# A change to a kernel

A Trainium2 kernel in Tile. Each change is traced through the code before it is run; then its result is given, and at the end why.

## The inputs

From the reference program:

~~~python
kernel_name = 'mk_adaln_attn_ffn_d1_seqx_r4_ac83b5'
~~~

The reference program's inputs, by name, type and shape:

~~~text
x: float32 [2, 1024, 256]
cond_8: float32 [2, 8]
L0_cond_W_base: float32 [256, 256]
L0_cond_b_base: float32 [256]
L0_cond_As: float32 [8, 16, 256]
L0_cond_Bs: float32 [8, 256, 16]
L0_attn_in_proj_w: float32 [1024, 256]
L0_attn_out_proj_w: float32 [256, 512]
L0_attn_conv_w_f: float32 [512, 4]
L0_attn_conv_b_f: float32 [512]
L0_attn_x_proj_w_f: float32 [48, 512]
L0_attn_dt_proj_w_f: float32 [512, 16]
L0_attn_dt_proj_b_f: float32 [512]
L0_attn_A_log_f: float32 [512, 16]
L0_attn_D_f: float32 [512]
L0_attn_conv_w_r: float32 [512, 4]
L0_attn_conv_b_r: float32 [512]
L0_attn_x_proj_w_r: float32 [48, 512]
L0_attn_dt_proj_w_r: float32 [512, 16]
L0_attn_dt_proj_b_r: float32 [512]
L0_attn_A_log_r: float32 [512, 16]
L0_attn_D_r: float32 [512]
L0_cond2_weight: float32 [8, 256, 256]
L0_cond2_mask: float32 [256, 256]
L0_cond2_bias: float32 [256]
L0_ffn_Wg: float32 [256, 8]
L0_ffn_bg: float32 [8]
L0_ffn_W1: float32 [8, 256, 1024]
L0_ffn_W2: float32 [8, 1024, 256]
L0_ffn_W3: float32 [8, 256, 1024]
~~~

## The kernel

This version passes the check below. Parts that the changes do not touch are left out, as marked.

~~~python
from contextlib import ExitStack
from functools import partial
import concourse.bass as bass
import concourse.tile as tile
from concourse import mybir
from concourse.bass import ds, ts
from concourse.masks import make_identity, make_upper_triangular
from concourse._compat import with_exitstack
F32 = mybir.dt.float32
BF16 = mybir.dt.bfloat16
I32 = mybir.dt.int32
AF = mybir.ActivationFunctionType
ALU = mybir.AluOpType
AX = mybir.AxisListType
PSUM = bass.MemoryType.PSUM
P = 128
B, L, DM = 2, 1024, 256
NT = B * L
DI, NS, DTR, DC = 512, 16, 16, 4
NE, HF = 8, 1024
TC = 512
KD = DM // P
KI = DI // P
KH = HF // P
NCH = L // TC
PADX = DC - 1
QW = 32
NI = P // QW
NG = NS // NI
NQ = DI // QW
LORA_SCALE = 2.0
NTC = NT // TC
NTT = NT // P
NBLK = 2 * NTT + NE - 1
FIRST = 8
WBUFS = 3
ROW_B, ROW_C, ROW_DT, XROWS = 0, 32, 64, 80
# ... lines 38 to 61 left out
):
    nc = tc.nc
    const = ctx.enter_context(tc.tile_pool(name="const", bufs=1))
    ident = const.tile([P, P], F32, name="ident")
    make_identity(nc, ident)
    xT = const.tile([P, KD, NT], F32, name="xT")
    xT_src = xT_in.rearrange("(k p) t -> p k t", p=P)
    wbotT = const.tile([P, B, KD, DM], F32, name="wbotT")
    c2_bias_sb = const.tile([P, KD], F32, name="c2_bias_sb")
    moe_dram = ctx.enter_context(tc.tile_pool(name="moe_dram", bufs=1, space=bass.MemoryType.DRAM))
    yrows = moe_dram.tile([NT + P, DM], F32, name="yrows")
    xrows = moe_dram.tile([NT + P, DM], F32, name="xrows")
    xrows0 = moe_dram.tile([L, DM], F32, name="xrows0")
    in_eff = const.tile([P, B, KD, 2 * DI], F32, name="in_eff")
    xp = const.tile([P, KI, L + 2 * PADX], F32, name="xp")
    wg_sb = const.tile([P, KD, NE], F32, name="wg_sb")
    bg_sb = const.tile([P, NE], F32, name="bg_sb")
    logits = const.tile([P, NTT, NE], F32, name="logits")
    consumed = const.tile([P, NE], F32, name="consumed")
    eid = const.tile([P, WBUFS + NBLK], F32, name="eid")
    ctl = const.tile([P, 2, NBLK], I32, name="ctl")
    pair = ctx.enter_context(tc.tile_pool(name="pair", bufs=2))
    small = ctx.enter_context(tc.tile_pool(name="small", bufs=2))
    mamba = ExitStack()
    dram = mamba.enter_context(tc.tile_pool(name="dram", bufs=2, space=bass.MemoryType.DRAM))
    mconst = mamba.enter_context(tc.tile_pool(name="mconst", bufs=1))
    in_bias = mconst.tile([P, 2 * KI], F32, name="in_bias")
    dirs = []
    for tag, (conv_w, conv_b, xprojT, dtprojT, dt_b, a_log, d_skip) in (("f", dir_f), ("r", dir_r)):
        dirs.append(
            dict(
                conv_w=mconst.tile([P, KI, DC], F32, name=f"conv_w_{tag}"),
                conv_b=mconst.tile([P, KI], F32, name=f"conv_b_{tag}"),
                xprojT=mconst.tile([P, KI, XROWS], F32, name=f"xprojT_{tag}"),
                dtprojT=mconst.tile([XROWS, DI], F32, name=f"dtprojT_{tag}"),
                dt_b=mconst.tile([P, KI], F32, name=f"dt_b_{tag}"),
                a=mconst.tile([P, NQ, NG], F32, name=f"a_{tag}"),
                d=mconst.tile([P, KI], F32, name=f"d_{tag}"),
                ddiag=mconst.tile([P, KI, P], F32, name=f"ddiag_{tag}"),
            )
        )
    def load_dir(rev):
        conv_w, conv_b, xprojT, dtprojT, dt_b, a_log, d_skip = (dir_f, dir_r)[rev]
        w = dirs[rev]
        nc.scalar.dma_start(w["conv_w"], conv_w.rearrange("(k p) c -> p k c", p=P))
        nc.scalar.dma_start(w["conv_b"], conv_b)
# ... lines 108 to 114 left out
        nc.scalar.dma_start(w["d"], d_skip)
    def ready_dir(rev):
        w = dirs[rev]
        nc.scalar.activation(w["a"], w["a"], AF.Exp)
        nc.gpsimd.tensor_scalar(w["a"], w["a"], -1.0, None, ALU.mult)
        for d in range(KI):
            nc.gpsimd.tensor_scalar(w["ddiag"][:, d, :], ident, w["d"][:, d : d + 1], None, ALU.mult)
    cdiag = mconst.tile([P, KI, DC, P], F32, name="cdiag")
    def conv_diagonals(rev, d):
        for k in range(DC):
            nc.gpsimd.tensor_scalar(
                cdiag[:, d, k, :], ident, dirs[rev]["conv_w"][:, d, k : k + 1], None, ALU.mult
            )
    with (
        tc.tile_pool(name="fold_sb", bufs=1) as fsb,
        tc.tile_pool(name="c2", bufs=1) as c2,
        tc.tile_pool(name="fold_ps", bufs=2, space=PSUM) as fps,
    ):
        w_baseT_sb = fsb.tile([P, KD, DM], F32, name="w_baseT_sb")
        asT_sb = fsb.tile([P, KD, P], F32, name="asT_sb")
        bsT_sb = fsb.tile([P, DM], F32, name="bsT_sb")
        crow_sb = fsb.tile([P, B], F32, name="crow_sb")
        b_base_sb = fsb.tile([P, KD], F32, name="b_base_sb")
        in_projT_sb = fsb.tile([P, KD, 2 * DI], F32, name="in_projT_sb")
# ... lines 139 to 152 left out
        as_ps = fps.tile([P, DM], F32, tag="w", name="as_ps")
        for k in range(KD):
            nc.tensor.transpose(as_ps[:, ts(k, P)], asT_sb[:, k, :], ident)
        as_sb = fsb.tile([P, DM], F32, name="as_sb")
        nc.vector.tensor_copy(as_sb, as_ps)
        bsT_w = fsb.tile([P, B, DM], F32, name="bsT_w")
        w_eff = fsb.tile([P, B, KD, DM], F32, name="w_eff")
        def effective(b):
# ... lines 161 to 163 left out
            for m in range(KD):
                pw = fps.tile([P, DM], F32, tag="w", name=f"pw_{b}_{m}")
                for k in range(KD):
                    cols = ts(k, P)
                    nc.tensor.matmul(
                        pw[:, cols], bsT_w[:, b, ts(m, P)], as_sb[:, cols], start=True, stop=False
                    )
                    nc.tensor.matmul(
                        pw[:, cols], w_baseT_sb[:, k, ts(m, P)], ident, start=False, stop=True
                    )
                nc.vector.tensor_copy(w_eff[:, b, m, :], pw)
        def effective_in(b, n):
            for k in range(KD):
                pe = fps.tile([P, DI], F32, tag="e", name=f"pe_{b}_{k}_{n}")
                for m in range(KD):
                    nc.tensor.matmul(
                        pe,
                        w_eff[:, b, m, ts(k, P)],
                        in_projT_sb[:, m, ts(n, DI)],
                        start=(m == 0),
                        stop=(m == KD - 1),
                    )
                nc.vector.tensor_copy(in_eff[:, b, k, ts(n, DI)], pe)
        def bias_in(n):
            pib = fps.tile([P, KI], F32, tag="w", name=f"pib_{n}")
            for m in range(KI):
                for k in range(KD):
                    nc.tensor.matmul(
                        pib[:, m : m + 1],
                        in_projT_sb[:, k, ds(n * DI + m * P, P)],
                        b_base_sb[:, k : k + 1],
                        start=(k == 0),
                        stop=(k == KD - 1),
                    )
            nc.vector.tensor_copy(in_bias[:, ts(n, KI)], pib)
# ... lines 199 to 207 left out
        c2_w_sb = c2.tile([P, NE, KD, DM], F32, name="c2_w_sb")
        c2_m_sb = c2.tile([P, KD, DM], F32, name="c2_m_sb")
        y_sb = c2.tile([P, B * NE], F32, name="y_sb")
# ... lines 211 to 217 left out
        for b in range(B):
            wb = wbotT[:, b]
            for g in range(NE):
                y_bg = y_sb[:, b * NE + g : b * NE + g + 1]
                if g == 0:
                    nc.vector.tensor_scalar(wb, c2_w_sb[:, g], y_bg, None, ALU.mult)
                else:
                    nc.vector.scalar_tensor_tensor(wb, c2_w_sb[:, g], y_bg, wb, ALU.mult, ALU.add)
# ... lines 226 to 228 left out
    out_projT_sb = mconst.tile([P, KI, DM], F32, name="out_projT_sb")
# ... lines 230 to 240 left out
    fold = mconst.tile([P, QW], F32, name="fold")
# ... lines 242 to 245 left out
    hpool = mamba.enter_context(tc.tile_pool(name="hpool", bufs=4, **own))
    ring = mamba.enter_context(tc.tile_pool(name="ring", bufs=3, **own))
    ps_b = mamba.enter_context(tc.tile_pool(name="ps_b", bufs=1, space=PSUM, **own))
    ps_a = mamba.enter_context(tc.tile_pool(name="ps_a", bufs=2, space=PSUM, **own))
    ps_y = mamba.enter_context(tc.tile_pool(name="ps_y", bufs=1, space=PSUM, **own))
    ps_m = mamba.enter_context(tc.tile_pool(name="ps_m", bufs=1, space=PSUM, **own))
    order = []
    for b in range(B):
        order += [(b, 0, c) for c in range(NCH)] + [(b, 1, c) for c in reversed(range(NCH))]
    nblk = len(order)
    total = nblk * NQ
    starting = True
    turn_no = [0]
    def bank(name):
        turn_no[0] += 1
        if starting and turn_no[0] % 3:
            return ps_a.tile([P, TC], F32, tag="da", name=name)
        return ps_m.tile([P, TC], F32, tag="mm", name=name)
    nc.gpsimd.memset(xp[:, :, 0:PADX], 0.0)
    nc.gpsimd.memset(xp[:, :, PADX + L : L + 2 * PADX], 0.0)
    def project(ps, b, m, cols):
        for k in range(KD):
            nc.tensor.matmul(
                ps, in_eff[:, b, k, ts(m, P)], xT[:, k, cols], start=(k == 0), stop=(k == KD - 1)
            )
    def step(product, act=(), hold=1, vector=(), pool=(), then=()):
        return dict(
            product=product,
            act=list(act),
            hold=hold,
            vector=list(vector),
            pool=list(pool),
            then=list(then),
        )
    def step_in(b, c, m):
        box = {}
        def product():
            box["ps"] = bank(f"px_{b}_{c}_{m}")
            project(box["ps"], b, m, ds(b * L + c * TC, TC))
        def evict():
            nc.scalar.activation(
                xp[:, m, ds(PADX + c * TC, TC)],
                box["ps"],
                AF.Identity,
                bias=in_bias[:, m : m + 1],
            )
        return step(product, [evict])
    szs = {}
    def step_gate(i, m):
        b, rev, c = order[i]
        box = {}
        def product():
            if m == 0:
                szs[i] = pair.tile([P, KI, TC], F32, tag="sz", name=f"sz_{i}")
            box["ps"] = bank(f"pz_{i}_{m}")
            project(box["ps"], b, KI + m, ds(b * L + c * TC, TC))
        def evict():
            nc.scalar.activation(
                szs[i][:, m, :], box["ps"], AF.Identity, bias=in_bias[:, KI + m : KI + m + 1]
            )
        return step(product, [evict])
    blocks = {}
    def steps_prepare(i):
        b, rev, c = order[i]
        w = dirs[rev]
        nm = f"{b}_{rev}_{c}"
        blk = blocks[i] = {}
        blk["xc"] = xc = pair.tile([P, KI, TC], F32, tag="xc", name=f"xc_{nm}")
        out = []
        def conv(d):
            box = {}
            def product():
                box["ps"] = bank(f"pcv_{nm}_{d}")
                for k in range(DC):
                    off = c * TC + (2 * PADX - k if rev else k)
                    nc.tensor.matmul(
                        box["ps"],
                        cdiag[:, d, k, :],
                        xp[:, d, ds(off, TC)],
                        start=(k == 0),
                        stop=(k == DC - 1),
                    )
            def evict():
                done = nc.scalar.activation(
                    xc[:, d, :],
                    box["ps"],
                    AF.Silu if starting else AF.Identity,
                    bias=w["conv_b"][:, d : d + 1],
                )
                if starting and d == KI - 1:
                    exp_and_log_after(done)
            return step(product, [evict])
        def exp_and_log_after(done):
            with tc.issue_after(done.ins):
                nc.scalar.preload_act_table_set("natural_log_exp_and_others")
        def silus():
            if rev:
                nc.scalar.activation(szs[i], szs[i], AF.Silu)
            exp_and_log_after(nc.scalar.activation(xc, xc, AF.Silu))
        def x_proj():
            box = {}
            def product():
                box["ps"] = bank(f"pd_{nm}")
                for k in range(KI):
                    nc.tensor.matmul(
                        box["ps"][0:XROWS, :],
                        w["xprojT"][:, k, :],
                        xc[:, k, :],
                        start=(k == 0),
                        stop=(k == KI - 1),
                    )
            def evict():
                blk["xdbl"] = small.tile([XROWS, TC], F32, tag="xdbl", name=f"xdbl_{nm}")
                nc.scalar.copy(blk["xdbl"], box["ps"][0:XROWS, :])
            def write_c():
                blk["crow"] = dram.tile([NI, NG * TC], F32, tag="crow", name=f"crow_{nm}")
                nc.sync.dma_start(
                    blk["crow"].rearrange("i (s t) -> (i s) t", s=NG),
                    blk["xdbl"][ROW_C : ROW_C + NS, :],
                )
            def read_c(s):
                if s == 0:
                    blk["c4"] = pair.tile([P, NG, TC], F32, tag="c4", name=f"c4_{nm}")
                nc.sync.dma_start(
                    blk["c4"][:, s, :],
                    blk["crow"][:, ts(s, TC)].unsqueeze(1).to_broadcast([NI, QW, TC]),
                )
            reads = [partial(read_c, s) for s in range(NG)]
            return step(product, [evict], then=[write_c, None, *reads])
        def delta(d):
            box = {}
            def product():
                box["ps"] = bank(f"pt_{nm}_{d}")
                nc.tensor.matmul(
                    box["ps"],
                    w["dtprojT"][ROW_DT : ROW_DT + DTR, ts(d, P)],
                    blk["xdbl"][ROW_DT : ROW_DT + DTR, :],
                    start=True,
                    stop=True,
                )
                if d == 0:
                    blk["rows"] = dram.tile([2, DI, TC], F32, tag="rows", name=f"rows_{nm}")
            def tile_(tag):
                box[tag] = small.tile([P, TC], F32, tag=tag, name=f"{tag}_{nm}_{d}")
                return box[tag]
            bias = w["dt_b"][:, d : d + 1]
            adder = nc.vector if starting and d < 2 else nc.gpsimd
            def evict1():
                nc.scalar.activation(tile_("dt"), box["ps"], AF.Relu, bias=bias)
            def evict2():
                nc.scalar.activation(tile_("ev"), box["ps"], AF.Abs, bias=bias)
            def act1():
                nc.scalar.activation(box["ev"], box["ev"], AF.Exp, scale=-1.0)
            def act2():
                nc.scalar.activation(tile_("u"), box["ev"], AF.Identity, bias=1.0)
            def act3():
                nc.scalar.activation(tile_("av"), box["u"], AF.Ln)
            def act4():
                nc.scalar.activation(box["u"], box["u"], AF.Identity, bias=-1.0)
            def add1():
                adder.tensor_tensor(box["ev"], box["ev"], box["u"], ALU.subtract)
            def add2():
                adder.tensor_tensor(box["av"], box["av"], box["ev"], ALU.add)
            def add3():
                adder.tensor_tensor(box["dt"], box["dt"], box["av"], ALU.add)
            def add4():
                adder.tensor_tensor(box["u"], box["dt"], xc[:, d, :], ALU.mult)
            def write1():
                nc.sync.dma_start(blk["rows"][0, ts(d, P), :], box["dt"])
            def write2():
                blk["wrote"] = nc.sync.dma_start(blk["rows"][1, ts(d, P), :], box["u"])
                blk["written"] = d + 1
            return step(
                product,
                [evict1, evict2, act1, act2, act3, act4],
                hold=2,
                pool=[add1, add2, add3, add4],
                then=[write1, write2],
            )
        out += [conv(d) for d in range(KI)]
        if i + 1 < nblk and order[i + 1][1] != rev:
            out[-1]["pool"] += [partial(conv_diagonals, 1 - rev, d) for d in range(KI)]
        if not starting:
            out[-1]["act"].append(silus)
            out[-1]["hold"] = 2
        out.append(x_proj())
        out += [delta(d) for d in range(KI)]
        return out
    def step_out(i, m):
        b, rev, c = order[i]
        box = {}
        def product():
            assert (i, KI - 1) in taken
            box["ps"] = bank(f"po_{i}_{m}")
            for k in range(KI):
                nc.tensor.matmul(
                    box["ps"],
                    out_projT_sb[:, k, ts(m, P)],
                    ysums[c][:, k, :],
                    start=(k == 0),
                    stop=(k == KI - 1),
                )
        def evict():
            x_m = xT[:, m, ds(b * L + c * TC, TC)]
            nc.vector.tensor_tensor(x_m, x_m, box["ps"], ALU.add)
        return step(product, hold=0, vector=[evict])
    taken = set()
    states, ysums, hbs, spreads, das, quads = {}, {}, {}, {}, {}, {}
    def broadcast_b(i):
        b4 = blocks[i]["b4"] = ps_b.tile([P, NG, TC], F32, tag="b4", name=f"b4_{i}")
        for s in range(NG):
            nc.tensor.matmul(
                b4[:, s, :],
                sel[:, s].rearrange("n i c -> n (i c)"),
                blocks[i]["xdbl"][ROW_B : ROW_B + NS, :],
                start=True,
                stop=True,
            )
    def spread(j):
        i, g = divmod(j, NQ)
        rows = blocks[i]["rows"]
        assert blocks[i].get("written", 0) > g // NI, (i, g)
        out = []
        for w, tag in enumerate(("dt4", "dtx4")):
            t = ring.tile([P, TC], F32, tag=tag, name=f"{tag}_{j}")
            nc.sync.dma_start(
                t, rows[w, ts(g, QW), :].unsqueeze(0).to_broadcast([NI, QW, TC])
            )
            out.append(t)
        spreads[j] = out
    def decay(j, s):
        if j >= total:
            return
        i, g = divmod(j, NQ)
        da = das[j, s] = ps_a.tile([P, TC], F32, tag="da", name=f"da_{j}_{s}")
        a = dirs[order[i][1]]["a"]
        nc.scalar.activation(da, spreads[j][0], AF.Exp, scale=a[:, g, s : s + 1])
    def inject(j):
        i, g = divmod(j, NQ)
        b, rev, c = order[i]
        if i % NCH == 0 and g == 0:
            states[b, rev] = small.tile([P, NQ, NG], F32, tag="state", name=f"state_{i}")
        hb = hbs[j] = hpool.tile([P, NG, TC], F32, tag="hb", name=f"hb_{j}")
        nc.vector.tensor_tensor(
            hb,
            spreads[j][1].unsqueeze(1).to_broadcast([P, NG, TC]),
            blocks[i]["b4"],
            ALU.mult,
        )
    def scan(j, s):
        i, g = divmod(j, NQ)
        b, rev, c = order[i]
        turned = -1 if rev else 1
        h_s = hbs[j][:, s, ::turned]
        nc.vector.tensor_tensor_scan(
            h_s,
            das.pop((j, s))[:, ::turned],
            h_s,
            0.0 if i % NCH == 0 else states[b, rev][:, g, s : s + 1],
            ALU.mult,
            ALU.add,
        )
    def readout(j):
        i, g = divmod(j, NQ)
        b, rev, c = order[i]
        hb = hbs[j]
        if i % NCH != NCH - 1:
            nc.gpsimd.tensor_copy(states[b, rev][:, g, :], hb[:, :, 0 if rev else TC - 1])
        if j + 1 < total:
            nc.gpsimd.tensor_tensor(hb, hb, blocks[i]["c4"], ALU.mult)
            return
        for s in range(NG):
            eng = nc.vector if s == NG - 1 else nc.gpsimd
            eng.tensor_tensor(hb[:, s, :], hb[:, s, :], blocks[i]["c4"][:, s, :], ALU.mult)
    def add_states(group):
        i, g = divmod(group[0], NQ)
        b, rev, c = order[i]
        d = g // NI
        w, xc = dirs[rev], blocks[i]["xc"]
        if g % NI == 0:
            yp = quads[i] = ps_y.tile([P, TC], F32, tag="yp", name=f"yp_{i}_{d}")
            nc.tensor.matmul(
                yp, w["ddiag"][:, d, :], xc[:, d, :], start=True, stop=False, skip_group_check=True
            )
            if rev:
                nc.tensor.matmul(
                    yp, ident, ysums[c][:, d, :], start=False, stop=False, skip_group_check=True
                )
        yp = quads[i]
        for s in range(NG):
            for j in group:
                q = j % NI
                nc.tensor.matmul(
# ... lines 539 to 543 left out
                    tile_position=(0, q * QW),
                    skip_group_check=True,
                )
        for j in group:
            del hbs[j]
    def take(i, d):
        b, rev, c = order[i]
        if not rev and d == 0:
            ysums[c] = pair.tile([P, KI, TC], F32, tag="ysum", name=f"ysum_{i}")
        yp, ysum = quads[i], ysums[c]
        taken.add((i, d))
        if rev:
            nc.vector.tensor_tensor(ysum[:, d, :], szs[i][:, d, :], yp, ALU.mult)
        else:
            nc.scalar.copy(ysum[:, d, :], yp)
    outs, b_left = {}, []
    def last_out(m, ks):
        if m not in outs:
            if m == 0:
                outs[m] = ps_m.tile([P, TC], F32, tag="mm", name="po_last_0")
            else:
                b_left.append(ps_b.tile([P, NG, TC], F32, tag="b4", name="b_left"))
# ... lines 566 to 574 left out
    XT = in_eff[:, 0, :, 0:TC]
    xr = in_eff[:, 0, :, TC : 2 * TC].rearrange("p h (q m) -> p h q m", m=DM)
    NQC = TC // P
    NT0 = L // P
    def rows_product(px, t, m):
        for k in range(KD):
            nc.tensor.matmul(
                px,
                wbotT[:, t * TC // L, k, ts(m, P)],
                xT[:, k, ts(t, TC)],
                start=(k == 0),
                stop=(k == KD - 1),
            )
    def rows_evict(px, m):
        nc.scalar.activation(XT[:, m, :], px, AF.Identity, bias=c2_bias_sb[:, m : m + 1])
    def rows_sum(t, m):
        acc = xT[:, m, ts(t, TC)]
        nc.gpsimd.tensor_tensor(acc, acc, XT[:, m, :], ALU.add)
    def logits_product(plog):
        for q in range(NQC):
            for k in range(KD):
                nc.tensor.matmul(
                    plog[:, q, :],
                    XT[:, k, ts(q, P)],
                    wg_sb[:, k, :],
                    start=(k == 0),
                    stop=(k == KD - 1),
                )
    def logits_evict(plog, t):
        nc.vector.tensor_tensor(
            logits[:, ts(t, NQC), :], plog, bg_sb.unsqueeze(1).to_broadcast([P, NQC, NE]), ALU.add
        )
    def turn_rows(pt, h):
        for q in range(2):
            for k in range(KD):
                nc.tensor.transpose(pt[:, q, ts(k, P)], XT[:, k, ts(2 * h + q, P)], ident)
    def turn_evict(pt, h):
        nc.scalar.copy(xr[:, h], pt)
    def write_rows(t, h, eng):
        for dest in (xrows, xrows0)[: 2 if t < NCH else 1]:
            eng.dma_start(
                dest[ds(t * TC + h * 2 * P, 2 * P), :].rearrange("(q p) m -> p q m", p=P), xr[:, h]
            )
    def steps_rows(t):
        def banked(shape, product, evict, nm):
            box = {}
            def start():
                n = 1
                for k in shape[1:]:
                    n *= k
                ps = bank(nm)[:, 0:n]
                if len(shape) == 3:
                    ps = ps.rearrange("p (a b) -> p a b", a=shape[1])
                box["ps"] = ps
                product(ps)
            return start, lambda: evict(box["ps"])
        out = []
        for m in range(KD):
# ... lines 633 to 635 left out
            sums = [partial(rows_sum, t, k) for k in range(KD)] if m == KD - 1 else []
            out.append(step(start, [evict], pool=sums))
        start, evict = banked([P, NQC, NE], logits_product, partial(logits_evict, t=t), f"plog_{t}")
        out.append(step(start, hold=0, vector=[evict]))
        for h in range(2):
            start, evict = banked(
                [P, 2, DM], partial(turn_rows, h=h), partial(turn_evict, h=h), f"pxr_{t}_{h}"
            )
            out.append(step(start, [evict], then=[partial(write_rows, t, h, nc.sync)]))
        return out
    col = const.tile([P, P], F32, name="col")
    col128 = const.tile([P, NBLK], F32, name="col128")
    rank = const.tile([P, NE], F32, name="rank")
    place = const.tile([P, 3], F32, name="place")
    tilenum = const.tile([P, NTT], F32, name="tilenum")
    ones = const.tile([P, P], BF16, name="ones")
    earlier = const.tile([P, P], BF16, name="earlier")
    def routing_constants():
        def iota(t, pattern, base=0, per_partition=0):
            nc.gpsimd.iota(
                t,
                pattern=pattern,
                base=base,
                channel_multiplier=per_partition,
                allow_small_or_imprecise_dtypes=True,
            )
        iota(col, [[1, P]])
# ... lines 663 to 666 left out
        iota(place[:, 1:2], [[0, 1]], base=NT + P, per_partition=1)
        nc.gpsimd.memset(place[:, 2:3], 0.0)
        make_upper_triangular(nc, earlier, val=1.0, diag=False)
        nc.gpsimd.memset(ones, 1.0)
        nc.gpsimd.tensor_tensor(earlier, earlier, ones, ALU.subtract)
        nc.gpsimd.memset(eid[:, 0:WBUFS], -1.0)
    gates_of, index_of = {}, {}
    def routing(ph, f32, bf16, hoff):
# ... lines 675 to 677 left out
        V = nc.vector
        E = nc.gpsimd if ph == 0 else V
        G = [P, nt, NE]
        def tiles(flat_, **sizes):
            names = " ".join(sizes)
            return flat_.rearrange(f"p ({names}) -> p {names}", **sizes)
# ... lines 684 to 689 left out
        seg = tiles(f32(NE * nt), e=NE, t=nt)
        nc.gpsimd.memset(seg, 1.0)
        nc.gpsimd.memset(seg[:, :, 0:1], 0.0)
        rank_b = rank.unsqueeze(1).to_broadcast(G)
        def argmax(i, logit):
            top, hot = tops[:, i], hots[:, i]
            return [
                lambda: V.tensor_reduce(top, logit, AX.X, ALU.max),
                lambda: V.tensor_tensor(
                    hot, logit, top.unsqueeze(2).to_broadcast(G), ALU.is_equal
                ),
                lambda: V.tensor_tensor(hot, hot, rank_b, ALU.mult),
                lambda: V.tensor_reduce(win, hot, AX.X, ALU.max),
                lambda: V.tensor_tensor(hot, rank_b, win.unsqueeze(2).to_broadcast(G), ALU.is_equal),
            ]
# ... lines 705 to 718 left out
        ]
        r["exp"] = [lambda: nc.scalar.activation(g2, g2, AF.Exp)]
        r["denominator"] = [lambda: E.tensor_scalar(g1, g2, 1.0, None, ALU.add)]
        r["inverse"] = [lambda: nc.vector.reciprocal(g1, g1)]
        vals = tiles(bf16(5 * n2), c=5, n=n2)
        rest = f32(n2)
        flat = gates.rearrange("p i t -> p (i t)")
        def number(i):
            return lambda: E.tensor_copy(vals[:, 0, ts(i, nt)], tilenum[:, 0:nt])
# ... lines 728 to 752 left out
        box = {}
        def rank_product(ps):
            box["rank"] = ps[:, 0 : npairs + NE]
            pr = ps[:, 0:npairs]
            nc.tensor.matmul(
                pr, ones, cum.rearrange("p e t -> p (e t)"), start=True, stop=False
            )
            nc.tensor.matmul(
                pr, earlier, picked.rearrange("p e t -> p (e t)"), start=False, stop=True
            )
            nc.tensor.matmul(
                ps[:, npairs : npairs + NE], ones, cum[:, :, nt - 1], start=True, stop=True
            )
        r["rank"] = rank_product
        r["rank_out"] = [lambda: nc.scalar.copy(ranked, box["rank"])]
        K = nt
# ... lines 769 to 771 left out
        FB = [P, NE, K]
# ... lines 773 to 793 left out
        ET = [P, NE, nt]
        r["places"] = [lambda: V.tensor_tensor(starts, ends, per, ALU.subtract)]
        if ph == 0:
            r["places"] += [
                lambda: V.tensor_scalar(lo, starts, float(nb), float(P), ALU.min, ALU.mult),
                lambda: V.tensor_scalar(hi, ends, float(nb), float(P), ALU.min, ALU.mult),
                lambda: V.tensor_tensor(consumed, hi, lo, ALU.subtract),
                lambda: V.tensor_scalar(lo, starts, float(P), None, ALU.mult),
            ]
        else:
            r["places"] += [
                lambda: V.tensor_scalar(lo, starts, float(P), None, ALU.mult),
                lambda: V.tensor_tensor(lo, lo, consumed, ALU.subtract),
            ]
# ... lines 808 to 823 left out
        OK = [P, n2, nb + 1]
# ... lines 825 to 842 left out
        after = tiles(f32(nb * NE), k=nb, e=NE)
        AB = [P, nb, NE]
        cols = ds(WBUFS + j0, nb)
        r["experts"] = [
# ... lines 847 to 852 left out
            lambda: V.tensor_reduce(eid[:, cols], after, AX.X, ALU.add),
            lambda: V.tensor_scalar(eid[:, cols], eid[:, cols], float(NE - 1), None, ALU.min),
            lambda: V.tensor_copy(ctl[:, 0, ds(j0, nb)], eid[:, cols]),
            lambda: V.tensor_tensor(
# ... lines 857 to 860 left out
        PARTS = 4
        HV = [P, n2 // PARTS, 5, nb]
        def values(part):
            return lambda: E.tensor_tensor(
                hv[:, part],
                hot[:, part].unsqueeze(2).to_broadcast(HV),
                vals[:, :, part].rearrange("p c n -> p n c").unsqueeze(3).to_broadcast(HV),
                ALU.mult,
            )
        r["values"] = [values(ts(k, n2 // PARTS)) for k in range(PARTS)]
        def places_hot(i):
            if ph == 0:
                return [
                    partial(
# ... lines 875 to 877 left out
                        off[:, i * nt + k : i * nt + k + 1],
                        None,
                        ALU.is_equal,
                    )
                    for k in range(nt)
                ]
            HO = [P, nt, P]
# ... lines 885 to 895 left out
        def slots_product(ps):
            box["slots"] = ps[:, 0 : 5 * nb]
            for n in range(n2):
                nc.tensor.matmul(
                    box["slots"],
                    hoff[n // nt][:, n % nt, :],
                    hv[:, n].rearrange("p c k -> p (c k)"),
                    start=(n == 0),
                    stop=(n == n2 - 1),
                )
        r["slots"] = slots_product
        r["slots_out"] = [lambda: nc.scalar.copy(slots, box["slots"])]
        gate = gates_of[ph] = const.tile([P, nb], F32, name=f"gate_{ph}")
        index = index_of[ph] = const.tile([P, nb], I32, name=f"index_{ph}")
# ... lines 910 to 925 left out
    def slot_of(j):
        ph = int(j >= FIRST)
        return ph, j - ph * FIRST
    def gather(j, xg):
        ph, k = slot_of(j)
        nc.gpsimd.indirect_dma_start(
            out=xg,
            out_offset=None,
            in_=xrows if ph else xrows0,
            in_offset=bass.IndirectOffsetOnAxis(ap=index_of[ph][:, k : k + 1], axis=0),
        )
# ... lines 937 to 946 left out
    def load_first(part):
        if not first_expert:
            first_expert.append(nc.sync.value_load(ctl[0:1, 0, 0:1], min_val=0, max_val=NE - 1))
        e = ds(first_expert[0], 1)
        w1_sb, w3_sb, w2_sb = wbufs[0]
# ... lines 952 to 961 left out
    def load_weights(j):
        if j < WBUFS:
            wbufs.append(
                (
                    pair.tile([P, KD, HF], F32, tag="sz", name=f"w1_{j}"),
                    pair.tile([P, KD, HF], F32, tag="xc", name=f"w3_{j}"),
                    pair.tile([P, KH, DM], F32, tag="c4", name=f"w2_{j}"),
# ... lines 969 to 978 left out
    with tc.high_priority():
        last = []
        for st in [step_in(0, 0, m) for m in range(KI)] + steps_prepare(0):
            st["product"]()
            for f in st["act"] + st["pool"]:
                f()
            if st["pool"]:
                for f in st["then"]:
                    f()
            else:
                last += [f for f in st["then"] if f]
            if blocks[0].get("written") == 2 and last:
                with tc.issue_after(blocks[0]["wrote"].ins):
                    for f in last:
# ... lines 993 to 996 left out
    def background(i):
        b, rev, c = order[i]
        new = [k for k in range(1, nblk) if order[k][0] != order[k - 1][0]]
        first = [step_in(0, 1, m) for m in range(KI)] if i == 0 else []
        out = [step_out(i - 1, m) for m in range(KD)] if i and order[i - 1][1] else []
        between = []
        if i + 1 in new:
            between += [step_in(b + 1, 1, m) for m in range(KI)]
        if i + 2 in new:
            between += [step_in(b + 1, 0, m) for m in range(KI)]
        if i + 2 < nblk and order[i + 2][1]:
            between += [step_gate(i + 2, m) for m in range(KI)]
        if i + 1 == nblk:
            return t00[2:] + out + [rank_step] + t11 + [None, slot_step]
        *conv, x_proj, d0, d1, d2, d3 = steps_prepare(i + 1)
        assert len(conv) == KI
        deltas = [d0, d1, d2, d3]
        tail = []
        if i + 3 == nblk:
            tail = t01[:2]
        elif i + 2 == nblk:
            between, tail = t01[2:] + t00[:1], t00[1:2]
        rest = [None, x_proj]
        for st in deltas:
            rest += [st, between.pop(0) if between else None]
        return first + conv[:2] + out + conv[2:] + rest + between + tail
    t01, t00, t11 = (steps_rows(t) for t in (1, 0, NCH + 1))
    extra = {}
    def beside(i, g, **what):
        at = extra.setdefault(i * NQ + g, dict(sp=[], act=[], vector=[], pool=[]))
        for k, fs in what.items():
            at[k] += fs
    beside(5, 0, pool=[routing_constants])
    r0 = {}
    def route_first():
        slots = [
            small.tile([P, TC], F32, tag=tag, name=f"route_{tag}") for tag in ("dt", "ev", "u")
        ]
        free = [0] * len(slots)
        def f32(n):
            k = next(k for k in range(len(slots)) if free[k] + n <= TC)
            free[k] += n
            return slots[k][:, free[k] - n : free[k]]
        half = small.tile([P, 2 * TC], BF16, tag="av", name="route_av")
        used = [0]
        def bf16(n):
            used[0] += n
            assert used[0] <= 2 * TC
            return half[:, used[0] - n : used[0]]
        hoff = [
            small.tile([P, NT0, P], BF16, tag=tag, name=f"hoff_0_{tag}") for tag in ("dt", "ev")
        ]
        r0.update(routing(0, f32, bf16, hoff))
        r0["xg"] = small.tile([P, 2, DM], F32, tag="u", name="xg_first")
        halves = small.tile([P, 2, DM], F32, tag="av", name="zeros")
        nc.gpsimd.memset(halves[:, 0, :], 0.0)
        r0["zeros"] = halves[:, 0, :]
        r0["xs"] = halves[:, 1, :].rearrange("p (k t) -> p k t", k=KD)
    def zero(t0, n):
        nc.sync.dma_start(
            yrows[ds(t0 * P, n * P), :].rearrange("(t p) m -> p t m", p=P),
            r0["zeros"].unsqueeze(1).to_broadcast([P, n, DM]),
        )
    def zero_spare():
        nc.sync.dma_start(xrows[NT : NT + P, :], r0["zeros"])
        zero(NTT, 1)
    def run(*keys):
        def f():
            for k in keys:
                for g in r0[k]:
                    g()
        return [f]
    def run_rank():
        return r0["rank"](bank("prank"))
    def run_slots():
        return r0["slots"](bank("pslot"))
    rank_step = step(run_rank, run("rank_out"))
    slot_step = step(run_slots, run("slots_out"))
    last_block = nblk - 1
    for k in range(4):
        beside(last_block, 1 + k, sp=[partial(zero, k * NTT // 4, NTT // 4)])
    beside(last_block, 5, sp=[zero_spare])
    beside(last_block, 0, act=[route_first])
    beside(last_block, 1, vector=run("first"))
    beside(last_block, 2, vector=run("second"))
    beside(last_block, 3, vector=run("picked", "cum"))
    beside(last_block, 4, act=run("exp"))
    beside(last_block, 5, pool=run("denominator"))
    beside(last_block, 6, vector=run("inverse", "counts", "ends"))
    beside(last_block, 7, vector=run("places"), pool=run("gates"))
    beside(last_block, 8, vector=run("blocks"))
    beside(last_block, 9, vector=run("experts"), pool=run("hot_0"))
    beside(last_block, 10, pool=run("hot_1", "values"))
    beside(last_block, 13, pool=run("index") + [lambda: gather(0, r0["xg"][:, 0, :])])
    beside(last_block, 14, pool=[lambda: gather(1, r0["xg"][:, 1, :])])
    for k in range(4):
        beside(last_block, 11 + k, sp=[partial(load_first, k)])
    beside(last_block, 14, sp=[lambda: load_weights(1)])
    traced = nc.cur_bb.bb.instructions
    pinned = {}
    def pin(start):
        no_sync = mybir.DependencyInfo(
            mybir.DependencyClass.NoSync, mybir.DependencyReason.DATA
        )
        for ins in traced[start:]:
            if ins.engine in pinned:
                tc.add_manual_dep(ins, pinned[ins.engine], no_sync, reason="in order")
            pinned[ins.engine] = ins.name
    AHEAD = 2
    ACT_CAP, POOL_CAP = 4, 2
    steps, held = [], 0
    act_q, pool_q, vec_q, takes, sp_q = [], [], [], {}, {}
    def begin(st):
        nonlocal held
        st["product"]()
        held = st["hold"] + len(st["vector"])
        for k, f in enumerate(st["act"]):
            act_q.append((f, k < st["hold"], st if k == len(st["act"]) - 1 else None))
        vec_q.extend(st["vector"])
    def after_act(j, st):
        if st["pool"]:
            pool_q.extend((f, st if k == len(st["pool"]) - 1 else None) for k, f in enumerate(st["pool"]))
        else:
            after_pool(j, st)
    def after_pool(j, st):
        for k, f in enumerate(st["then"]):
            if f:
                sp_q.setdefault(j + (1 if st["pool"] else 1 + k), []).append(f)
    mark = len(traced)
    broadcast_b(0)
    for j in range(AHEAD):
        spread(j)
    decay(0, 0)
    decay(0, 1)
    pin(mark)
    for j in range(total):
        mark = len(traced)
        i, g = divmod(j, NQ)
        if g == 0:
            steps += background(i)
        for f in sp_q.pop(j, ()):
            f()
        if j + AHEAD < total:
            spread(j + AHEAD)
        more = extra.pop(j, dict(sp=[], act=[], vector=[], pool=[]))
        for f in more["sp"]:
            f()
        inject(j)
        acts = []
        if ("act", j) in takes:
            acts.append((takes.pop(("act", j)), False, None))
        while act_q and len(acts) < ACT_CAP:
            acts.append(act_q.pop(0))
        for f, frees, st in acts:
            f()
            held -= frees
            if st:
                after_act(j, st)
        for f in more["act"]:
            f()
        if g == NQ - 1 and i + 1 < nblk:
            broadcast_b(i + 1)
        if steps and not held:
            st = steps.pop(0)
            if st:
                begin(st)
        if j and g % 2 == 0:
            add_states((j - 2, j - 1))
            i0, g0 = divmod(j - 2, NQ)
            if g0 % NI == NI - 2:
                rev0 = order[i0][1]
                takes["vec" if rev0 else "act", j + 1 if rev0 else j + 2] = partial(
                    take, i0, g0 // NI
                )
        if j + KD >= total:
            last_out(j + KD - total, range(KI - 1))
        for s in range(NG):
            scan(j, s)
            decay(j + (s + 2) // NG, (s + 2) % NG)
            if s == 1 and ("vec", j) in takes:
                takes.pop(("vec", j))()
            elif s == NG - 2:
                for f in more["vector"]:
                    f()
            elif s == NG - 1 and vec_q:
                vec_q.pop(0)()
                held -= 1
        for f, st in [pool_q.pop(0) for _ in range(min(POOL_CAP, len(pool_q)))]:
            f()
            if st:
                after_pool(j, st)
        for f in more["pool"]:
            f()
        readout(j)
        pin(mark)
    assert not (steps or act_q or pool_q or vec_q or sp_q or extra or takes)
    NH = HF // TC
    def hidden(j, n, xs, pa, pb, h):
        w1_sb, w3_sb, _ = wbufs[j % WBUFS]
        for w_sb, ps in ((w1_sb, pa), (w3_sb, pb)):
            for k in range(KD):
                nc.tensor.matmul(
                    ps, xs[:, k, :], w_sb[:, k, ts(n, TC)], start=(k == 0), stop=(k == KD - 1)
                )
        nc.scalar.activation(h, pa, AF.Silu)
        nc.vector.tensor_tensor(h, h, pb, ALU.mult)
    mark = len(traced)
    last_t = NTC - NCH
    add_states((total - 2, total - 1))
    xg = r0["xg"][:, 0, :]
    nc.vector.tensor_scalar(xg, xg, gates_of[0][:, 0:1], None, ALU.mult)
    pt = b_left[0][:, 0, 0:DM].rearrange("p (k t) -> p k t", k=KD)
    for k in range(KD):
# ... lines 1210 to 1212 left out
    h_first = small.tile([P, TC], F32, tag="dt", name="h_0_0")
# ... lines 1214 to 1221 left out
    work = ctx.enter_context(tc.tile_pool(name="work", bufs=2, **own))
    gath = ctx.enter_context(tc.tile_pool(name="gath", bufs=6, **own))
    moe = ctx.enter_context(tc.tile_pool(name="moe", bufs=1, **own))
    ps_ab = ctx.enter_context(tc.tile_pool(name="ps_ab", bufs=2, space=PSUM, **own))
    ps_t = ctx.enter_context(tc.tile_pool(name="ps_t", bufs=2, space=PSUM, **own))
    ps_o = ctx.enter_context(tc.tile_pool(name="ps_o", bufs=2, space=PSUM, **own))
    def scale(j):
        ph, k = slot_of(j)
        xg = coming[j]
        nc.vector.tensor_scalar(xg, xg, gates_of[ph][:, k : k + 1], None, ALU.mult)
    def turn(j):
        xg = coming.pop(j)
        pt = ps_t.tile([P, KD, P], F32, tag="t", name=f"pxs_{j}")
        for k in range(KD):
            nc.tensor.transpose(pt[:, k, :], xg[:, ts(k, P)], ident)
        xs = work.tile([P, KD, P], F32, tag="xs", name=f"xs_{j}")
        nc.vector.tensor_copy(xs, pt)
        return xs
    def first_layer(j, n, xs):
        pa = ps_ab.tile([P, TC], F32, tag="pa", name=f"pA_{j}_{n}")
        pb = ps_ab.tile([P, TC], F32, tag="pb", name=f"pB_{j}_{n}")
        h = work.tile([P, TC], F32, tag=f"h{n}", name=f"h_{j}_{n}")
        hidden(j, n, xs, pa, pb, h)
        return h
    def turn_hidden(j, h):
        hT = work.tile([P, KH, P], F32, tag="hT", name=f"hT_{j}")
        per = TC // P
        for n in range(NH):
            pt = ps_t.tile([P, per, P], F32, tag="t", name=f"phT_{j}_{n}")
            for k in range(per):
                nc.tensor.transpose(pt[:, k, :], h[n][:, ts(k, P)], ident)
            copy = nc.scalar.copy if n % 2 == 0 else nc.vector.tensor_copy
            copy(hT[:, ts(n, per), :], pt)
        return hT
    def second_layer(j, hT):
        w2_sb = wbufs[j % WBUFS][2]
        po = ps_o.tile([P, DM], F32, tag="po", name=f"pO_{j}")
        for k in range(KH):
            nc.tensor.matmul(po, hT[:, k, :], w2_sb[:, k, :], start=(k == 0), stop=(k == KH - 1))
        y = work.tile([P, DM], F32, tag="y", name=f"y_{j}")
        nc.scalar.copy(y, po)
        ph, k = slot_of(j)
        nc.gpsimd.indirect_dma_start(
            out=yrows,
            out_offset=bass.IndirectOffsetOnAxis(ap=index_of[ph][:, k : k + 1], axis=0),
            in_=y,
            in_offset=None,
            compute_op=ALU.add,
        )
    GATHERS = 3
    coming = {1: r0["xg"][:, 1, :]}
    def fetch(j):
        coming[j] = gath.tile([P, DM], F32, tag="xg", name=f"xg_{j}")
        gather(j, coming[j])
    made = []
    def made_of(dtype, n):
        made.append(moe.tile([P, n], dtype, name=f"route_{len(made)}"))
        return made[-1]
    hoff = [moe.tile([P, NTT, P], BF16, name=f"hoff_1_{i}") for i in range(2)]
    r1 = routing(1, partial(made_of, F32), partial(made_of, BF16), hoff)
    def rank_1():
        r1["rank"](ps_o.tile([P, NE * NTT + NE], F32, tag="po", name="prank_1"))
    def slots_1():
        r1["slots"](ps_o.tile([P, 5 * (NBLK - FIRST)], F32, tag="po", name="pslot_1"))
# ... lines 1286 to 1299 left out
    ]
    assert 3 * (FIRST - GATHERS - 1) + 1 == len(slices)
    def route(j):
        if j and slices:
            for f in slices.pop(0):
                f()
    mark = len(traced)
    for j in range(2, GATHERS):
        fetch(j)
    xs, before = r0["xs"], None
    for j in range(NBLK):
        if j + 1 < NBLK:
            scale(j + 1)
        h = [first_layer(j, 0, xs) if j else h_first]
        route(j)
        hT = turn_hidden(j - 1, before) if j else None
        for n in range(1, NH):
            h.append(first_layer(j, n, xs))
        if not j:
            for m in range(KD):
                px = ps_t.tile([P, TC], F32, tag="t", name=f"pX_{last_t}_{m}")
# ... lines 1321 to 1328 left out
        if not j:
            plog = ps_o.tile([P, NQC, NE], F32, tag="po", name=f"plog_{last_t}")
            logits_product(plog)
            logits_evict(plog, last_t)
            for k in range(2):
                pt = ps_t.tile([P, 2, DM], F32, tag="t", name=f"pxr_{last_t}_{k}")
# ... lines 1335 to 1344 left out
        before = h
    second_layer(NBLK - 1, turn_hidden(NBLK - 1, before))
    pin(mark)
    yrs = [pair.tile([P, L // P, DM], F32, tag="ysum", name=f"yr_{b}") for b in range(B)]
# ... lines 1349 to 1351 left out
    for t in range(NTC):
        yr = yrs[t // NCH][:, ts(t % NCH, NQC), :]
        for m in range(KD):
            pt = ps_ab.tile([P, TC], F32, tag="pa" if m == 0 else "pb", name=f"pyT_{t}_{m}")
# ... lines 1356 to 1360 left out
def kernel(**inputs):
# ... lines 1362 to 1365 left out
    def rows(v):
        return np.reshape(v, (-1, P)).T
# ... lines 1368 to 1401 left out
    for name, v in laid.items():
        v = np.ascontiguousarray(v)
        arrays[f"in_{name}_dram"] = v
        ap[name] = nc.dram_tensor(
            f"in_{name}_dram", v.shape, mybir.dt.from_np(v.dtype), kind="ExternalInput"
        ).ap()
    out = nc.dram_tensor("out_0_dram", (DM, NT), F32, kind="ExternalOutput").ap()
# ... lines 1409 to 1423 left out
~~~

## The check

Each version is built for the chip and then run in the instruction-level simulator with its race detector on. The run must end, and the outputs must be finite and agree with the reference within bounds. A version can fail by a data race, a semaphore race, a deadlock, NaN or inf, wrong values, a read of memory that it has not written, or a refusal by the build. The simulator fills memory that was never written with NaN and refuses most reads of bytes that still belong to an earlier tile. Tile gives a tile its slot at its first write; tiles of one tag take their slots in the order in which the code first writes them, while other ready work may be reordered; a deadlock over slots is found when the kernel is built.

## Change 1, to the kernel above

~~~diff
--- before.py
+++ after.py
@@ -338,13 +338,23 @@
         def exp_and_log_after(done):
             with tc.issue_after(done.ins):
                 nc.scalar.preload_act_table_set("natural_log_exp_and_others")
-        def silus():
-            if rev:
-                nc.scalar.activation(szs[i], szs[i], AF.Silu)
-            exp_and_log_after(nc.scalar.activation(xc, xc, AF.Silu))
+        def silu(v, tag):
+            box = {}
+            def act1():
+                box["e"] = small.tile([P, TC], F32, tag=tag, name=f"silu_{tag}_{nm}")
+                nc.scalar.activation(box["e"], v, AF.Exp, scale=-1.0)
+            def act2():
+                nc.scalar.activation(box["e"], box["e"], AF.Ln, bias=1.0)
+            def act3():
+                nc.scalar.activation(box["e"], box["e"], AF.Exp, scale=-1.0)
+            def multiply():
+                nc.gpsimd.tensor_tensor(v, v, box["e"], ALU.mult)
+                blk["silus"] = blk.get("silus", 0) + 1
+            return [act1, act2, act3], multiply
         def x_proj():
             box = {}
             def product():
+                assert starting or blk["silus"] == (2 * KI if rev else KI)
                 box["ps"] = bank(f"pd_{nm}")
                 for k in range(KI):
                     nc.tensor.matmul(
@@ -423,11 +433,15 @@
                 then=[write1, write2],
             )
         out += [conv(d) for d in range(KI)]
+        if not starting:
+            for d, tag in enumerate(("ev", "u", "av", "dt")):
+                for v in [xc[:, d, :]] + ([szs[i][:, d, :]] if rev else []):
+                    acts, multiply = silu(v, tag)
+                    out[d]["act"] += acts
+                    out[d]["pool"].append(multiply)
+            out[-1]["hold"] = len(out[-1]["act"])
         if i + 1 < nblk and order[i + 1][1] != rev:
             out[-1]["pool"] += [partial(conv_diagonals, 1 - rev, d) for d in range(KI)]
-        if not starting:
-            out[-1]["act"].append(silus)
-            out[-1]["hold"] = 2
         out.append(x_proj())
         out += [delta(d) for d in range(KI)]
         return out
@@ -1103,7 +1117,7 @@
                 tc.add_manual_dep(ins, pinned[ins.engine], no_sync, reason="in order")
             pinned[ins.engine] = ins.name
     AHEAD = 2
-    ACT_CAP, POOL_CAP = 4, 2
+    ACT_CAP, POOL_CAP = 6, 2
     steps, held = [], 0
     act_q, pool_q, vec_q, takes, sp_q = [], [], [], {}, {}
     def begin(st):
@@ -1156,6 +1170,7 @@
             f()
         if g == NQ - 1 and i + 1 < nblk:
             broadcast_b(i + 1)
+        print("B", i, g, "steps", len(steps), "held", held, "actq", len(act_q), "poolq", len(pool_q), flush=True)
         if steps and not held:
             st = steps.pop(0)
             if st:
~~~

### Trace

1. The diff, hunk by hunk.
   - Hunk 1 replaces `silus` with `silu(v, tag)`: three ACT passes (Exp, Ln, Exp) into a `small` tile, then a GpSimd multiply in place on `xc[:, d, :]` or `szs[i][:, d, :]`. It also adds an assert in `x_proj`.
   - Hunk 2 adds those passes to every conv step built once `starting` is False, under tags `ev`, `u`, `av`, `dt`, and sets `out[-1]["hold"] = len(out[-1]["act"])`, which is 4 forward and 7 reverse (it was 2).
   - Hunk 3 raises `ACT_CAP` from 4 to 6.
   - Hunk 4 adds a Python `print`, which emits no instruction.

2. Arithmetic and operands. Exp(-v), then Ln(1+e), then Exp(-ln) gives sigmoid, and the multiply gives silu. The Trainium skill lists exp and ln together in `natural_log_exp_and_others`, the set already preloaded. The multiply is GpSimd on SBUF only, a legal placement. `box["e"]` is written by `act1` before `act2` reads it.

3. Is `szs[i]` present when `steps_prepare(i)` slices it? `step_gate(2, 0)` begins at g=11 of block 0, and `steps_prepare(2)` runs at block 1, g=0. For block 6 the gates begin at block 4, g=9. The key exists, and the gate evicts precede the silu passes in `act_q`.

4. Slots, `small` with bufs=2. In block 1, conv 0 takes two `ev` tiles at g=3. The second needs the `ev` of delta 3, last read by `add2`, traced at g=1. The second `u` tile, at g=4, needs delta 3's `write2`, traced at g=3. Each release is traced before the claim, so pinned orders form no cycle here. Block 2 is as close: the second `ev` claim is at g=2 and `add2` at g=1. This closes.

5. The assert `blk["silus"] == (2 * KI if rev else KI)`. Block 0: conv 3 begins at g=7, its 4 acts run at g=8, its multiply is first in `pool_q` at g=8, and `x_proj` begins at g=9 with silus=4. Block 1 (at a reverse preparation, that of block 2):
   - g=3: 6 of conv 0's 7 acts.
   - g=4: the last one and 5 of conv 1.
   - g=5: 2 of conv 1 and 4 of conv 2; conv 3 begins with held=7.
   - g=6: one take, 3 of conv 2, 2 of conv 3; held=5, so no step begins.
   - g=7: the other 5; held=0, the `None` is popped, the last two multiplies are traced.
   - g=8: `x_proj` with silus=8. The assert holds.

6. That trace shows a side effect: at a reverse preparation one iteration begins no step. Formerly conv 3 had two acts, both run in the iteration after it began. Does the slip reach code placed by fixed g? The `beside(last_block, ...)` calls are fixed, while `steps` are not.

7. Old schedule up to the last block.
   - Block 0 has 18 steps and spills two; block 1 begins at g=2 and ends at g=15.
   - Block 2 ends at g=13. Blocks 3 and 4 fill 16 iterations each.
   - Block 5: conv at 0–3, `None` 4, `x_proj` 5, eight steps 6–13, `t01[:2]` at 14 and 15.
   - Block 6: conv 0–3, `None` 4, `x_proj` 5, eight at 6–13, tail `t00[1]` at 14.
   - Block 7 starts clean: `t00[2]` at g=0.

8. New schedule.
   - Block 1 ends with its last gate at block 2, g=0. Block 2 then runs conv at 1–4, is held at 5, `None` 6, `x_proj` 7, eight at 8–15.
   - Blocks 3 and 4 fill 0–15. The `step_out` steps begin at g=2, after the `take` of g=1, so `assert (i, KI - 1) in taken` holds.
   - Block 5: conv 0–3; at g=4 the acts are 4 of conv 2 and 2 of conv 3, held=5, nothing begins; `None` 5, `x_proj` 6, eight at 7–14, `t01[0]` at 15. `t01[1]` spills to block 6, g=0.
   - Block 6: conv 1–4; g=2 has a take and 5 conv 0 acts, and g=5 leaves held=5; `None` 6, `x_proj` 7, eight at 8–15. The tail `t00[1]` spills to block 7, g=0.

9. Block 7 then begins `t00[2]` at g=1, not g=0. In `steps_rows` that entry follows the KD=2 row steps: it is the logits step, `step(start, hold=0, vector=[evict])`. Its evict is `logits_evict(plog, 0)`, the writer of `logits[:, ts(0, NQC), :]`. It is popped at `elif s == NG - 1 and vec_q`, the last turn of the scan loop.

10. The reader: `beside(last_block, 1, vector=run("first"))` is called at `elif s == NG - 2` of that same g=1, one turn earlier. Step 9 puts the write after it in program order. The first routing phase covers the tokens of one batch (`hoff` has `NT0`=8 tiles), namely t=0 and t=1. The line binding `logit` for the phase is left out, but `argmax` takes `tensor_reduce(top, logit, AX.X, ALU.max)` and only `logits` holds the scores. Formerly the evict was at the end of g=0, before g=1. Now the t=0 columns of `logits`, a `const` tile, have no earlier writer: `t01` wrote t=1 only. Tile derives dependencies from code order, so it orders the late write after the read and does not supply the data.

11. Other fixed placements slip likewise. `rank_step` begins at g=6, so `rank_out` lands in the acts of g=7, while `run("inverse", "counts", "ends")` is at g=6. `slot_step` begins at g=13 and `slots_out` runs at g=14, while `run("index")` and `gather(0, ...)` are at g=13. The bodies of `counts` and `index` are left out, but both sat exactly one stage behind their producers. `ranked` and `slots` lie in recycled `small` space.

12. The closing assert over queues does not save this: block 7's 14 entries run from g=0 to g=13 and `slots_out` at g=14, so every queue empties and the build goes on.

13. Forecast: the silu arithmetic, slots and new assert hold, but the one-iteration slip makes `run("first")` read the t=0 logits before `logits_evict` writes them. This is fixed by trace order, so it holds on every schedule. The read of never-written memory is expected to be what is reported; NaN is its likely secondary form.

Verdict before the run: it reads memory that it has not written, or goes out of bounds (chance of passing: 4 in 100).

### Result

The version read memory that it had not written, or went out of bounds.

~~~text
RuntimeError: Attempt to read data for sbuf tensor logits_75 (id: 14) accessed memory that's partially uninitialized
~~~

## Trying a fix

Steps 9 and 10 found this fault: the message's `logits_75` is the `logits` tile whose t=0 columns `run("first")` reads early. The slip comes from `ACT_CAP` 6 against 7 acts per reverse conv. A cap of 8 fits those and one take, restoring every fixed placement, including those in step 11.

~~~diff
--- before.py
+++ after.py
@@ -1118,5 +1118,5 @@
             pinned[ins.engine] = ins.name
     AHEAD = 2
-    ACT_CAP, POOL_CAP = 6, 2
+    ACT_CAP, POOL_CAP = 8, 2
     steps, held = [], 0
     act_q, pool_q, vec_q, takes, sp_q = [], [], [], {}, {}
~~~

Each conv step's 7 acts now run in the next iteration, beside a take if there is one. In blocks 5 and 6 conv 3 is emptied at g=4 and `x_proj` begins at g=5 with 8 multiplies traced. Block 7 starts with `t00[2]` at g=0, so the logits are written first. No tile is added. The risk is an earlier claim of a `small` slot, or a value fault in the new silu that the read hid; both look small. Chance of passing: 86 in 100.

The patched version passed the check.

The run confirms that, with a cap of 8, the `logits` columns are written before `run("first")` reads them; the patched version was not run on a chip. The patch cures the fault and keeps all of the change. It gives up the tighter bound on one iteration: a reverse conv's seven queued ACT calls, with a take before them where there is one, are now pinned ahead of that iteration's decays.

## Why change 1 failed

The deciding rule comes from the code and the message: Tile orders conflicting accesses as the code writes them and supplies no missing data, so a read traced before the only write of its columns stays before it.

Before the change, conv 3 queued two acts under a cap of 4 and lost no iteration, so the logits step began at block 7, g=0, and its evict was traced in the iteration before that of the read.

The trace in hindsight. The forecast was right, by the right cause. Steps 8 to 10 decided it and hold: two slips against one spare iteration, then a reader one scan turn ahead of the writer.

Step 10's claim that phase 0 reads `logits` rested on left-out lines, and the message settles it. Step 11's bodies of `counts` and `index`, also left out, stay open, because the failing run stopped earlier. By hand count the patched version lacks that second slip: `rank_step` begins at g=5 and `slot_step` at g=12 again.

To carry over. When a change adds queued work or raises a hold in a hand-paced step schedule, recount when each later step begins and compare it with every call placed at a fixed iteration, down to the order inside that iteration.
